# A change to a kernel

A Trainium2 kernel in raw Bass. Each change is traced through the code before it is run; then its result is given, and at the end why.

## The kernel

This version passes the check below. Parts that the changes do not touch are left out, as marked.

~~~python
import itertools
from contextlib import ExitStack
import numpy as np
import concourse.bass as bass
from concourse import mybir
F32 = mybir.dt.float32
F32R = mybir.dt.float32r
BF16 = mybir.dt.bfloat16
U8 = mybir.dt.uint8
U32 = mybir.dt.uint32
I32 = mybir.dt.int32
ALU = mybir.AluOpType
# ... lines 13 to 25 left out
BATCH = ((0, 2), (2, 5), (5, 8))
BLK = 256
def build(nc, x_in, gamma_h, wq_h, wkv_h, wo_h, ln_g, ln_b, wqkv, wo_l, rt_q, rt_kv,
          router_w, router_b, w1, b1, w2, b2, out):
    pe, act, dve, pool, sp = nc.tensor, nc.scalar, nc.vector, nc.gpsimd, nc.sync
    ROWS, N, D = x_in.shape
    E, _, FF = w1.shape
# ... lines 33 to 41 left out
    BT = BLK // P
    STRIDE = [(r1 - r0) * N + BLK for r0, r1 in BATCH]
    LEAST = [2 * (r1 - r0) * N // BLK for r0, r1 in BATCH]
    BLOCKS = [n + E - 1 for n in LEAST]
    SPARE = [E * n for n in STRIDE]
    FIRST = [0, BLOCKS[0], BLOCKS[0] + BLOCKS[1]]
    STEPS = sum(BLOCKS)
    MAXM = 2 * T * max(r1 - r0 for r0, r1 in BATCH)
    MAXB, MAXI = max(BLOCKS), max(r1 - r0 for r0, r1 in BATCH) * N // BLK
# ... lines 51 to 55 left out
    with ctx:
# ... lines 57 to 150 left out
        e_row = sb("e_row", [P, len(BATCH), E])
# ... lines 152 to 180 left out
        xin = [sb(f"xin{i}", [P, BT, D]) for i in range(4)]
# ... lines 182 to 185 left out
        block_e = [sb(f"block_e{n}", [P, MAXB], I32) for n in range(len(BATCH))]
        block_row = [sb(f"block_row{n}", [P, MAXB], I32) for n in range(len(BATCH))]
        pad_row = [sb(f"pad_row{n}", [P, E], I32) for n in range(len(BATCH))]
        st_off = top[0]
        wqkv_st = at("wqkv_st", [P, C, 3 * INNER], F32, st_off)
        hf = [sb(f"hf{i}", [P, BLK]) for i in range(NH)]
        yout = [sb(f"yout{i}", [P, BT, D]) for i in range(4)]
# ... lines 193 to 197 left out
        xb = [at(f"xb{i}", [P, T, D], F32, off) for i, off in enumerate((xt_off, xt_off + T * D * 4, y_off, yr_off + T * (D + 1) * 4))]
        zeros = at("zeros", [P, BT, D], F32, xt_off + 4 * TG * D * 4)
        assert 4 * TG * D + BT * D <= 2 * C * PADDED
        xh = [at(f"xh{i}", [P, C, BLK], F32, x1_off + (T * D + i * C * BLK) * 4) for i in range(3)]
        b2_st = at("b2_st", [E, D], F32, x1_off + (T * D + 3 * C * BLK) * 4)
# ... lines 203 to 210 left out
        lg_2, lrank_2, l2nd_2, place_1 = (at(name, [P, TG, E], F32, junk_off + 2 * TG * E * E * 2 + i * TG * E * 4)
                                          for i, name in enumerate(("lg_2", "lrank_2", "l2nd_2", "place_1")))
# ... lines 213 to 218 left out
        made_d = [nc.dram_tensor(f"made_d{n}", [BLOCKS[n] * BLK, D], F32, kind="Internal").ap() for n in range(len(BATCH))]
        spots_d = [nc.dram_tensor(f"spots_d{n}", [SPARE[n], D], F32, kind="Internal").ap() for n in range(len(BATCH))]
# ... lines 221 to 228 left out
        s_const, s_small, s_late, s_wld = sem("const"), sem("small_ld"), sem("late_ld"), [sem(f"w_ld{i}") for i in range(5)]
# ... lines 230 to 234 left out
        s_ax, s_lq, s_ra, s_exa, s_pos, s_tab, s_zero = sem("xa_turned"), sem("logits_left"), sem("route_a"), sem("exp2_a"), sem("spots"), sem("table"), sem("pads")
# ... lines 236 to 266 left out
        ROW_AT = (0, 6, 12, 18, 26, 33, 41, 49)
        SHARES = ROW_AT[-1] + 9
        def row_at(tau, after):
            return [r for r, t in enumerate(ROW_AT) if t + after == tau]
        def step_at(tau):
            return [tau - STEP0] if 0 <= tau - STEP0 < STEPS else []
        def batch_of(s_):
            return sum(s_ >= f for f in FIRST) - 1
        def batch_of_row(r):
            return [n for n, (r0, r1) in enumerate(BATCH) if r0 <= r < r1][0]
        def last_of_batch(r):
            return r == BATCH[batch_of_row(r)][1] - 1
        ROW0 = STEP0 + FIRST[2] + 1
        def at_ticks(*after):
            return {ROW0 + d: tuple(i for i, e in enumerate(after) if e == d) for d in after}
# ... lines 282 to 290 left out
        def tick_jobs(tau):
            jobs = [("aT", r, i) for i in range(4) for r in row_at(tau, 4 + i // 2)]
            jobs += [("alq", r, i) for r in row_at(tau, 6) for i in range(2)]
            jobs += [("alg", r, 0) for r in row_at(tau, 7)]
            jobs += [("apos", r, 0) for r in row_at(tau, 9)]
# ... lines 296 to 382 left out
            for s in range(10):
                for job in ffn_jobs(k, s, GROUPS - 1):
                    job_no[job] = len(job_no)
        def jbank(job):
            return 6 + job_no[job] % 2
        job_in_order = list(job_no)
        def left(job):
            kind, x, i = job
            if kind == "aT":
                return s_ax, 4 * x + i + 1
            if kind == "alq":
                return s_lq, 2 * x + i + 1
            if kind == "alg":
                return s_ra, NA * x + 1
            if kind == "apos":
                return s_pos, NPOS * x + 2
            if kind == "T":
                return s_xlo, 2 * x + i + 1
            if kind == "lg":
                return s_rt, NR * x + 2
            if kind == "gt":
                return s_gT, x + 1
            if kind == "bias":
                return s_ba, 2 * x + i + 1
            if kind == "zt":
                return s_xlf, 4 * x + i + 1
            if kind == "qkv":
                return s_qkv, 25 * x + i + 1
            if kind == "srow":
                return s_srow, 4 * x + i + 1
            if kind == "ga":
                return s_hin, 2 * x + i + 1
            if kind == "hp":
                return s_hp, 6 * x + i + 1
            return (s_ho, ST * (x // 10) + x % 10 - T + 1) if heavy_tile(x) else (s_x2, light_before(x + 1))
        def qkv_at(i):
            g, k = (0, i) if i < 13 else (1, i - 13)
            if k < 8:
                return g, 1 - k // 4, k % 4
            return g, 2, k - 8 + 5 * g
        def qkv_with(kind, n):
            if kind < 2:
                return (8, 21)[n] if kind == 0 else (4, 17)[n]
            return 9 + n if n < 5 else 17 + n
        NR = 17
        NA, NPOS, NTAB = 11, 6, 17
        NHOME = 4
        NRK = 1 + 2 * (4 * T - 2) + 2
        TILES = 10 * ROWS
        def light_before(n):
            return n // 10 * T + min(n % 10, T)
        def rank_count(b, r, t, half):
            n = 1
            for rr in range(2):
                for tt in range(T):
                    n += (tt > 0) + (tt < T - 1)
                    if (rr, tt, 0) == (r, t, half):
                        return b * NRK + n
                    n += 2
                    if (rr, tt, 1) == (r, t, half):
                        return b * NRK + n
                n += 1
        CONST = 22
        NADD = 2
        def sent(engine, n):
            for r in range(*BATCH[n]):
                engine.wait_ge(s_sc[r % 4], 32 * T * (r // 4 + 1))
        def made(engine, n):
            end = FIRST[n] + BLOCKS[n]
            for i in range(4):
                engine.wait_ge(s_bst[i], 16 * ((end - 1 - i) // 4 + 1))
        def sp_program():
            x_v = x_in.rearrange("b (t p) d -> b p t d", p=P)
            out_v = out.rearrange("b (t p) d -> b p t d", p=P)
            x2_v = [x.rearrange("(t p) d -> p t d", p=P) for x in x2_d]
            def half(v, k):
                return v[k // 2][:, (k % 2) * TG:(k % 2 + 1) * TG, :]
            def row_load(r):
                if r >= 4:
                    sp.wait_ge(s_sc[r % 4], 32 * T * (r // 4))
                sp.dma_start(xb[r % 4][:, :, :], x_v[r]).then_inc(s_xa[r % 4], 16)
            def pads(n, i):
# ... lines 465 to 471 stand in the diff
                n = batch_of(s_)
                if s_ == FIRST[n]:
                    sent(sp, n)
                    sp.wait_ge(s_zero, 16 * E * (n + 1))
                if s_ >= 4:
                    sp.wait_ge(s_bT, s_ - 3)
                row = value(sp, block_row[n][0:1, s_ - FIRST[n]:s_ - FIRST[n] + 1], 0, SPARE[n] - BLK)
                sp.dma_start(xin[s_ % 4][:, :, :], spots_d[n][bass.ds(row, BLK), :].rearrange("(p s) d -> p s d", s=BT)).then_inc(s_bld[s_ % 4], 16)
            def block_store(s_):
                n = batch_of(s_)
                row = (s_ - FIRST[n]) * BLK
                sp.wait_ge(s_by, s_ + 1)
                sp.dma_start(made_d[n][row:row + BLK, :].rearrange("(p s) d -> p s d", s=BT), yout[s_ % 4][:, :, :]).then_inc(s_bst[s_ % 4], 16)
            def ffn_load(k):
                if k >= 3:
                    sp.wait_ge(s_st[k % 3], 16 * (k // 3))
                else:
                    sp.wait_ge(s_ast[0 if k < 2 else 1], 16 * (ROWS // 2))
                sp.wait_ge(s_hadd, 16 * ST * (k // 2 + 1))
                sp.dma_start(xbs(k)[:, :, :], half(x2_v, k)).then_inc(s_ld[k % 3], 16)
            def ffn_store(k):
                sp.wait_ge(s_acc, 4 * E * (k + 1))
                sp.wait_ge(s_ba, 2 * (k + 1))
                sp.dma_start(half(out_v, k), xbs(k)[:, :, :]).then_inc(s_st[k % 3], 16)
            sp.dma_start(xb[0][:, 0:TG, :], x_v[0][:, 0:TG, :]).then_inc(s_xa0, 16)
            sp.dma_start(xb[0][:, TG:T, :], x_v[0][:, TG:T, :]).then_inc(s_xa[0], 16)
            sp.dma_start(rw_st[:, :, :], router_w.rearrange("(c p) n -> p c n", p=P)).then_inc(s_wld[0], 16)
            row_load(1)
            sp.dma_start(w1_st[:, 0, :, :], w1.rearrange("e (c p) f -> p c e f", p=P)[:, 0]).then_inc(s_wld[1], 16)
            sp.dma_start(w1_st[:, 1, :, :], w1.rearrange("e (c p) f -> p c e f", p=P)[:, 1]).then_inc(s_wld[2], 16)
            sp.dma_start(w2_st[:, :, :], w2.rearrange("e p n -> p e n")).then_inc(s_wld[3], 16)
# ... lines 503 to 519 stand in the diff
                    sp.dma_start(b2_all[:, :, :].rearrange("p e n -> p (e n)"), b2.rearrange("(a e) n -> a (e n)", a=1).broadcast_to([P, E * D])).then_inc(s_b2all, 16)
                if tau == 18:
                    sp.wait_ge(s_wlo, 6)
                    sp.dma_start(w1_d, w1_s[:, :, :, :, :].rearrange("p e w c f -> p (e w c f)").bitcast(F32)).then_inc(s_wst, 16)
                    for n in range(2):
                        sp.dma_start(w2_d[n], w2_s[n][:, :, :].rearrange("p e n -> p (e n)").bitcast(F32)).then_inc(s_wst, 16)
                    sp.dma_start(b2_d, b2_s[:, :].bitcast(F32)).then_inc(s_wst, 16)
                if tau == 74:
                    attn_load(0, x_v)
                if tau == 100:
                    sp.dma_start(wqh_s[:, :, :], wq_h.rearrange("(c p) n -> p c n", p=P)).then_inc(s_late, 16)
                    sp.dma_start(wol_s[:, :, :], wo_l.rearrange("(c p) n -> p c n", p=P)).then_inc(s_late, 16)
                if tau == 106:
                    sp.dma_start(wkvh_s[:, :, :], wkv_h.rearrange("(c p) n -> p c n", p=P)).then_inc(s_late, 16)
                    sp.dma_start(woh_s[:, :, :], wo_h.rearrange("(c p) n -> p c n", p=P)).then_inc(s_late, 16)
            sp.wait_ge(s_bh, STEPS)
            attn_load(1, x_v)
            def selected_load(b, r):
                sp.wait_ge(s_sct[r], 16 * T * (b + 1))
                if r == 0 and b > 0:
                    sp.wait_ge(s_pv, 40 * b)
                sp.dma_start(hrow[r][:, :, :], hs_d[r][0:NSEL, :].rearrange("(s p) d -> p s d", p=P)).then_inc(s_hld[r], 16)
            for b in range(ROWS + 1):
                if b > 0:
                    sp.wait_ge(s_x2, T * b)
                    sp.dma_start(x2_v[b - 1], x1[(b - 1) % 2][:, :, :]).then_inc(s_ast[(b - 1) % 2], 16)
                    if b + 1 < ROWS:
                        attn_load(b + 1, x_v)
                if b < ROWS:
                    selected_load(b, 0)
                    selected_load(b, 1)
                if b == ROWS - 1:
                    ffn_load(0)
                    ffn_load(1)
                    sp.wait_ge(s_wst, 16 * 4)
                    sp.dma_start(w1_2[:, :, :, :, :].rearrange("p e w c f -> p (e w c f)").bitcast(F32), w1_d).then_inc(s_wback, 16)
                    for n in range(2):
                        sp.dma_start(w2_2[n][:, :, :].rearrange("p e n -> p (e n)").bitcast(F32), w2_d[n]).then_inc(s_wback, 16)
                if b == ROWS:
                    sp.wait_ge(s_pv, 40 * (ROWS - 1) + LIGHT)
                    sp.dma_start(b2_2[:, :].bitcast(F32), b2_d).then_inc(s_b2back, 16)
                    ffn_load(2)
            for k in range(GROUPS):
                ffn_store(k)
                if k + 3 < GROUPS:
                    ffn_load(k + 3)
            for i in range(3):
                sp.wait_ge(s_st[i], 16 * ((GROUPS - 1 - i) // 3 + 1))
        def attn_load(b, x_v):
            if b >= 2:
                sp.wait_ge(s_ast[b % 2], 16 * (b // 2))
            sp.dma_start(x1[b % 2][:, :, :], x_v[b]).then_inc(s_ald[b % 2], 16)
        def value(engine, where, least, most):
            return nc.values_load(where, engines=[engine.engine], min_val=least, max_val=most,
                                  skip_runtime_bounds_check_because="the table is made from counts of tokens, which bound it")
        def pe_program():
            def mm3(o, w, x, start, stop):
                pe.matmul(o, w[0], x[0], start=start, stop=False)
                pe.matmul(o, w[1], x[0], start=False, stop=False)
                return pe.matmul(o, w[0], x[1], start=False, stop=stop)
            def claim(job):
                if job_no[job] >= 2:
                    pe.wait_ge(*left(job_in_order[job_no[job] - 2]))
                return jbank(job)
            def ffn_turn(k, pr):
                pe.wait_ge(s_norm[0], 2 * k + pr + 1)
                tb = claim(("T", k, pr))
                tp = view(tb, "p (c n) -> p c n", c=C)
                for j in range(2):
                    for c in range(C):
                        ins = pe.transpose(tp[:, c, j * P:(j + 1) * P], y_t_2[:, 2 * pr + j, c * P:(c + 1) * P], ident[:, :])
                ins.then_inc(s_full)
            def ffn_logits(k):
                pe.wait_ge(s_xlo, 2 * k + 2)
                tb = claim(("lg", k, 0))
                lgp = bank[tb][:, 0:TG * 2 * E].rearrange("p (t w e) -> p t w e", w=2, e=E)
                for j in range(TG):
                    col = HALO + (k % 2) * NG + j * P
# ... lines 598 to 685 left out
            def block_turn(s_):
# ... lines 687 to 690 left out
                for j in range(BT):
# ... lines 692 to 694 left out
            def block_hidden(s_):
# ... lines 696 to 699 left out
                for c in range(C):
                    ins = pe.matmul(bank[2 + s_ % 2][:, 0:BLK], w1_now[s_ % 2][:, c, :], xh[s_ % 3][:, c, :], start=(c == 0), stop=(c == C - 1))
                ins.then_inc(s_bh)
                n = batch_of(s_)
                if s_ == FIRST[n]:
                    pe.wait_ge(s_tab, NTAB * (n + 1))
                if s_ == 0:
                    pe.wait_ge(s_wld[3], 16)
                e_pe[s_] = value(pe, block_e[n][0:1, s_ - FIRST[n]:s_ - FIRST[n] + 1], 0, E - 1)
            e_pe = {}
            def block_out(s_):
                w = w2_st[:, bass.ds(e_pe[s_], 1), :].rearrange("p a n -> p (a n)")
# ... lines 712 to 714 left out
                for j in range(BT):
# ... lines 716 to 860 left out
            pe.wait_ge(s_const, CONST)
            for tau in range(TICKS):
                todo = tick_jobs(tau)
                for s_ in step_at(tau):
                    block_turn(s_)
                for s_ in step_at(tau - 3):
                    block_out(s_)
                for s_ in step_at(tau - 1):
# ... lines 869 to 889 left out
        def act_program():
# ... lines 891 to 956 left out
                    act.wait_ge(s_full, job_no["alq", r - 1, i // 2] + 1)
                act.activation(xa[i // 2][:, :, i % 2 * 2 * P:(i % 2 + 1) * 2 * P], view(jbank(job), "p (c n) -> p c n", c=C), ACT.Copy).then_inc(s_ax)
            def row_logits(r, h):
                job = ("alq", r, h)
                act.wait_ge(s_full, job_no[job] + 1)
                if r >= 1:
                    act.wait_ge(s_full, job_no["alg", r - 1, 0] + 1)
                act.activation(lgT[h][:, :], bank[jbank(job)][0:E, :], ACT.Copy).then_inc(s_lq)
            def block_x(s_):
                act.wait_ge(s_bT, s_ + 1)
                if s_ >= 3:
                    act.wait_ge(s_bh, s_ - 2)
                act.activation(xh[s_ % 3][:, :, :], view(s_ % 2, "p (c n) -> p c n", c=C), ACT.Copy).then_inc(s_bx)
            def w1_copy(s_):
                n = batch_of(s_)
                if s_ == FIRST[n]:
                    act.wait_ge(s_tab, NTAB * (n + 1))
                if s_ == 0:
                    act.wait_ge(s_wld[1], 16)
                    act.wait_ge(s_wld[2], 16)
                    act.wait_ge(s_wlo, 6 + 3 * C)
                e_act[s_] = value(act, block_e[n][0:1, s_ - FIRST[n]:s_ - FIRST[n] + 1], 0, E - 1)
                if s_ >= 2:
                    act.wait_ge(s_bh, s_ - 1)
                act.activation(w1_now[s_ % 2][:, :, :], w1_st[:, :, bass.ds(e_act[s_], 1), :].rearrange("p c a f -> p c (a f)"), ACT.Copy).then_inc(s_w1c)
            def block_gelu(s_):
                act.wait_ge(s_bh, s_ + 1)
                if s_ >= NH:
                    act.wait_ge(s_bo, s_ - NH + 1)
                act.activation(hf[s_ % NH][:, :], bank[2 + s_ % 2][:, 0:BLK], ACT.Gelu, bias=b1_s[:, bass.ds(e_act[s_], 1)]).then_inc(s_bge)
            e_act = {}
            def attn_y(p, q):
                b, g = divmod(p, 2)
                if q == 0:
                    act.wait_ge(s_rstd[1], p + 1)
                    act.wait_ge(s_comb, NADD * (T * b + (g + 1) * TG))
                    if b > 0:
                        act.wait_ge(s_yr, T * b)
                        act.wait_ge(s_dot, 2 * T * b)
                ins = act.activation(y_row[:, g * TG + q, :], x1[b % 2][:, g * TG + q, :], ACT.Identity,
                                     bias=stat[1]["nm"][:, q:q + 1], scale=stat[1]["rs"][:, q:q + 1])
                if q == TG - 1:
                    ins.then_inc(s_norm[1])
            def attn_z(p, q):
                b, g = divmod(p, 2)
                if q == 0:
                    act.wait_ge(s_rstd[2], p + 1)
                    act.wait_ge(s_norm[1], p + 1)
                    act.wait_ge(s_comb, NADD * (T * b + (g + 1) * TG))
                    if b > 0:
                        act.wait_ge(s_full, job_no["zt", b - 1, 3] + 1)
                ins = act.activation(z_row[:, g * TG + q, :], y_row[:, g * TG + q, :], ACT.Identity,
                                     bias=stat[2]["nm"][:, q:q + 1], scale=stat[2]["rs"][:, q:q + 1])
                if q % 2:
                    ins.then_inc(s_norm[2])
            def attn_yr(b, t):
                if t == 0:
                    act.wait_ge(s_dot, 2 * T * (b + 1))
                    act.wait_ge(s_rn, 5 * 2 * (b + 1))
                    if b > 0:
                        for r in range(2):
                            act.wait_ge(s_sct[r], 16 * T * b)
                act.activation(yr[:, t, 0:D], y_row[:, t, :], ACT.Copy, scale=rn[:, t // TG, t % TG:t % TG + 1]).then_inc(s_yr)
            def evac(kind, x, i):
                job = (kind, x, i)
                if kind == "op" and not heavy_tile(x) or kind in ("lg", "alg", "apos"):
                    return
                if kind == "T":
                    ffn_hi(x, i)
                    return
                if kind == "aT":
                    row_turned(x, i)
                    return
                if kind == "alq":
                    row_logits(x, i)
                    return
                act.wait_ge(s_full, job_no[job] + 1)
                pv = bank[jbank(job)]
                if kind == "zt":
                    if x == 0 and i == 0:
                        sent(act, len(BATCH) - 1)
                        act.wait_ge(s_zero, 16 * E * len(BATCH))
                    if 4 * x + i > 1:
                        act.wait_ge(s_xll, 4 * x + i - 1)
                    tp = view(jbank(job), "p (c n) -> p c n", c=C)
                    col = HALO + i * 2 * P
                    for c in range(C):
                        act.activation(xt[0][:, c, col:col + 2 * P], tp[:, c, :], ACT.Identity, bias=lnb_s[:, c:c + 1], scale=lng_s[:, c:c + 1])
                        ins = act.activation(xf_t[i % 2][:, c, :], tp[:, c, :], ACT.Identity, bias=lnb_s[:, c:c + 1], scale=lng_s[:, c:c + 1])
                    ins.then_inc(s_xlf)
                elif kind == "qkv":
                    if x == 0 and i == 0:
                        act.wait_ge(s_bh, STEPS)
                        act.wait_ge(s_wst, 16 * 4)
                    g, kk, n = qkv_at(i)
                    if kk == 0:
                        ins = act.activation(qT[:, n, g * NG:(g + 1) * NG], pv[:, :], ACT.Copy, scale=DH ** -0.5)
                    elif kk == 1:
                        ins = act.activation(kT[:, n, HALO + g * NG:HALO + (g + 1) * NG], pv[:, :], ACT.Copy)
                    else:
                        ins = act.activation(V[:, n, :], pv[:, :], ACT.Copy)
                    ins.then_inc(s_qkv)
                elif kind == "srow":
                    if x == 0 and i == 0:
                        act.wait_ge(s_by, STEPS)
                    if x > 0 and i == 0:
                        act.wait_ge(s_rk, NRK * x)
                    act.activation(srow[:, i // 2, (i % 2) * 512:(i % 2 + 1) * 512], pv[:, :], ACT.Copy).then_inc(s_srow)
                elif kind == "ga":
                    if x > 0:
                        act.wait_ge(s_full, job_no["hp", x - 1, 5] + 1)
                    for c in range(C):
                        ins = act.activation(hin[i][:, c, :], pv[:, c * NSEL:(c + 1) * NSEL], ACT.Copy, scale=gam_s[:, c:c + 1])
                    ins.then_inc(s_hin)
                elif kind == "hp":
                    if i < 4:
                        dst = hq if i < 2 else hk
                        act.activation(dst[:, 2 * (i % 2):2 * (i % 2) + 2, :], view(jbank(job), "p (j n) -> p j n", j=2), ACT.Copy,
                                       scale=DH ** -0.5 if i < 2 else 1.0).then_inc(s_hp)
                    else:
                        if i == 4:
                            act.wait_ge(s_tok, x + 1)
                        act.activation(hv[:, i - 4, :], pv[:, :], ACT.Copy).then_inc(s_hp)
                else:
                    n = x % 10 - T
                    if n == 0 and x >= 10:
                        act.wait_ge(s_hadd, 16 * ST * (x // 10))
                    act.activation(ho[:, n, :], pv[:, 0:D], ACT.Copy).then_inc(s_ho)
            def exps(j):
                n, hp = tile_at(j)
                if j >= 4:
                    act.wait_ge(s_rden, j - 3)
                light = n % 10 < T
                if not light:
                    act.wait_ge(s_tp, j - NP + 1)
                for h in range(2):
                    g = 2 * j + h
                    act.wait_ge(s_nm, g + 1)
                    src = prob[j % NP][:, h, :] if light else bank[g % NS][:, 0:KEYS]
                    act.activation(prob[j % NP][:, h, :], src, ACT.Exp, bias=nmax[:, j % 4, h:h + 1], scale=-1.0 if light else 1.0,
                                   accum_out=den[:, j % 4, h:h + 1]).then_inc(s_soft)
            def turned(j):
                if j % 2:
                    return
                act.wait_ge(s_tp, j + 1)
                if j >= 2:
                    act.wait_ge(s_pv, j - 1)
                act.activation(probT[j % 2][:, :, :], view(3 + j % 2, "p (a n) -> p a n", a=4), ACT.Copy).then_inc(s_pt[0])
            def values_left(n):
                act.wait_ge(s_pv, 40 * (n // 10) + 4 * (n % 10) + HP)
                if n >= 1:
                    act.wait_ge(s_full, job_no["op", n - 1, 0] + 1)
                act.activation(oT_s[:, :, :], view(5, "p (c n) -> p c n", c=HC), ACT.Copy).then_inc(s_oT)
            act.dma_start(rb_s[:, :], router_b.rearrange("(a n) -> a n", a=1).broadcast_to([P, E]), allow_slow_non_contiguous=True).then_inc(s_small, 16)
            act.dma_start(b1_s[:, :], b1.rearrange("e f -> f e"), allow_slow_non_contiguous=True).then_inc(s_small, 16)
            act.dma_start(b2_st[:, :], b2).then_inc(s_small, 16)
            act.dma_start(gam_s[:, :], gamma_h.rearrange("(c p) -> p c", p=P), allow_slow_non_contiguous=True).then_inc(s_small, 16)
            act.dma_start(lng_s[:, :], ln_g.rearrange("(c p) -> p c", p=P), allow_slow_non_contiguous=True).then_inc(s_small, 16)
            act.dma_start(lnb_s[:, :], ln_b.rearrange("(c p) -> p c", p=P), allow_slow_non_contiguous=True).then_inc(s_small, 16)
            act.dma_start(rt_s[:, 0, :], rt_q.rearrange("(a n) -> a n", a=1).broadcast_to([P, D]), allow_slow_non_contiguous=True).then_inc(s_small, 16)
            act.dma_start(rt_s[:, 1, :], rt_kv.rearrange("(a n) -> a n", a=1).broadcast_to([P, D]), allow_slow_non_contiguous=True).then_inc(s_small, 16)
            act.wait_ge(s_const, CONST)
            for tau in range(TICKS):
                for s_ in step_at(tau - 2):
                    block_gelu(s_)
                for s_ in step_at(tau):
                    w1_copy(s_)
                    block_x(s_)
                for r in row_at(tau, 2):
                    row_rstd(r)
                for h in range(2):
                    for r in row_at(tau, 3 + h):
# ... lines 1129 to 1175 left out
        def dve_program():
# ... lines 1177 to 1250 left out
            def row_spots(r):
                n = NPOS * r
                b = batch_of_row(r)
                job = ("apos", r, 0)
                so_far = e_row[:, b, :] if r == BATCH[b][0] else run[:, :]
# ... lines 1256 to 1260 left out
                if r == BATCH[b][0] and b > 0:
                    dve.wait_ge(s_tab, NTAB * b)
# ... lines 1263 to 1270 left out
            def batch_table(b):
                n, nb, ni = NTAB * b, BLOCKS[b], (STRIDE[b] - BLK) // BLK
                dve.wait_ge(s_pos, NPOS * BATCH[b][1])
                if b > 0:
                    dve.wait_ge(s_tab, n)
                dve.tensor_tensor(count[:, :], run[:, :], e_row[:, b, :], ALU.subtract).then_inc(s_tab)
                dve.tensor_copy(pad_row[b][:, :], run[:, :]).then_inc(s_tab)
                dve.wait_ge(s_tab, n + 1)
                dve.tensor_tensor(over[:, :, 0:ni], count[:, :].unsqueeze(2).broadcast_to([P, E, ni]), i_blk[:, 0:ni].unsqueeze(1).broadcast_to([P, E, ni]), ALU.is_gt).then_inc(s_tab)
                dve.wait_ge(s_tab, n + 3)
                dve.tensor_reduce(need[:, :], over[:, :, 0:ni], AX_X, ALU.add).then_inc(s_tab)
                dve.wait_ge(s_tab, n + 4)
                dve.tensor_tensor(shut[:, :, :], need[:, :].unsqueeze(1).broadcast_to([P, E, E]), lower_e[:, :, :], ALU.mult).then_inc(s_tab)
                dve.wait_ge(s_tab, n + 5)
                dve.tensor_reduce(ahead[:, :], shut[:, :, :], AX_X, ALU.add).then_inc(s_tab)
                dve.wait_ge(s_tab, n + 6)
                dve.tensor_tensor(until[:, :], ahead[:, :], need[:, :], ALU.add).then_inc(s_tab)
                dve.scalar_tensor_tensor(out=base_f[:, 0:E], in0=ahead[:, :], scalar=-float(BLK), in1=e_row[:, b, :], op0=ALU.mult, op1=ALU.add).then_inc(s_tab)
                dve.memset(base_f[:, E:E + 1], float(SPARE[b] - BLK * LEAST[b])).then_inc(s_tab)
                dve.wait_ge(s_tab, n + 9)
                dve.tensor_tensor(jump[:, :], base_f[:, 1:E + 1], base_f[:, 0:E], ALU.subtract).then_inc(s_tab)
                dve.tensor_tensor(passed[:, 0:nb, :], i_row[:, 0:nb].unsqueeze(2).broadcast_to([P, nb, E]), until[:, :].unsqueeze(1).broadcast_to([P, nb, E]), ALU.is_ge).then_inc(s_tab)
                dve.wait_ge(s_tab, n + 11)
                dve.tensor_tensor(jumps[:, 0:nb, :], passed[:, 0:nb, :], jump[:, :].unsqueeze(1).broadcast_to([P, nb, E]), ALU.mult).then_inc(s_tab)
                dve.wait_ge(s_tab, n + 12)
                dve.tensor_reduce(block_f[:, 1, 0:nb], jumps[:, 0:nb, :], AX_X, ALU.add).then_inc(s_tab)
                dve.tensor_reduce(block_f[:, 0, 0:nb], passed[:, 0:nb, 0:E - 1], AX_X, ALU.add).then_inc(s_tab)
                dve.wait_ge(s_tab, n + 14)
                dve.tensor_copy(block_e[b][:, 0:nb], block_f[:, 0, 0:nb]).then_inc(s_tab)
                dve.scalar_tensor_tensor(out=block_f[:, 1, 0:nb], in0=block_f[:, 1, 0:nb], scalar=base_f[:, 0:1], in1=i_blk[:, 0:nb], op0=ALU.add, op1=ALU.add).then_inc(s_tab)
                dve.wait_ge(s_tab, n + 16)
                dve.scalar_tensor_tensor(out=block_row[b][:, 0:nb], in0=passed[:, 0:nb, E - 1], scalar=0.5, in1=block_f[:, 1, 0:nb], op0=ALU.is_lt, op1=ALU.mult).then_inc(s_tab)
            def batch_homes(b):
                n = NHOME * b
                k0, k1 = BATCH[b]
                m = (k1 - k0) * 2 * T
                v = spot_f[:, k0:k1, :, :].rearrange("p k c t -> p (k c t)")
                dve.wait_ge(s_tab, NTAB * (b + 1))
# ... lines 1309 to 1318 left out
            def block_left(s_):
                n = batch_of(s_)
                if s_ == FIRST[n]:
                    dve.wait_ge(s_tab, NTAB * (n + 1))
                if s_ == 0:
                    dve.wait_ge(s_b2all, 16)
                e = value(dve, block_e[n][0:1, s_ - FIRST[n]:s_ - FIRST[n] + 1], 0, E - 1)
# ... lines 1326 to 1328 left out
                dve.tensor_tensor(yout[s_ % 4][:, :, :], view(4 + s_ % 2, "p (t n) -> p t n", t=BT),
                                  b2_all[:, bass.ds(e, 1), :].broadcast_to([P, BT, D]), ALU.add).then_inc(s_by)
# ... lines 1331 to 1537 left out
            dve.wait_ge(s_const, CONST)
            for tau in range(TICKS):
                for s_ in step_at(tau - 4):
                    block_left(s_)
                for h in range(2):
                    for r in row_at(tau, h):
# ... lines 1544 to 1546 left out
                for r in row_at(tau, 10):
                    row_spots(r)
                    if last_of_batch(r):
                        batch_table(batch_of_row(r))
                for r in row_at(tau, 8):
                    row_route(r)
                for r in row_at(tau, 2):
                    row_shift(r)
                for r in row_at(tau, 12):
                    if last_of_batch(r):
                        batch_homes(batch_of_row(r))
# ... lines 1558 to 1577 left out
            made(dve, len(BATCH) - 1)
# ... lines 1579 to 1612 left out
        def pool_program():
# ... lines 1614 to 1656 left out
            def send(r, i):
# ... lines 1658 to 1661 left out
                pool.indirect_dma_start(spots_d[batch_of_row(r)], bass.IndirectOffsetOnAxis(spot[:, r, c, t:t + 1], 0), xb[r % 4][:, t, :], None).then_inc(s_sc[r % 4], 16)
# ... lines 1663 to 1667 left out
            def fetch(b, i):
                t, c = divmod(i, 2)
                n = batch_of_row(b)
                if i == 0:
                    pool.wait_ge(s_home, NHOME * (n + 1))
                    made(pool, n)
                    if b > 0:
                        pool.wait_ge(s_yr, T * b)
                        pool.wait_ge(s_dot, 2 * T * b)
                        pool.wait_ge(s_norm[2], 4 * b)
                        pool.wait_ge(s_full, job_no["zt", b - 1, 3] + 1)
                    else:
                        pool.wait_ge(s_wlo, 6 + 3 * C)
                part = (y_row, z_row)[c]
                pool.indirect_dma_start(part[:, t, :], None, made_d[n], bass.IndirectOffsetOnAxis(home[:, b, c, t:t + 1], 0)).then_inc(s_got[i], 16)
            def xl_lo(b, i):
                job = ("zt", b, i)
                pool.wait_ge(*left(job))
                col = HALO + i * 2 * P
                pool.tensor_tensor(xt[1][:, :, col:col + 2 * P], xf_t[i % 2][:, :, :], xt[0][:, :, col:col + 2 * P].bitcast(F32), ALU.subtract).then_inc(s_xll)
            def scatter(b, r, t):
                pool.wait_ge(s_place, 2 * b + r + 1)
                pool.wait_ge(s_yr, T * b + t + 1)
                if b > 0:
                    pool.wait_ge(s_hld[r], 16 * b)
                if b + t + r == 0:
                    pool.wait_ge(s_num, 1)
                pool.indirect_dma_start(hs_d[r], bass.IndirectOffsetOnAxis(place[:, b % 2, r, t:t + 1], 0), yr[:, t, :], None).then_inc(s_sct[r], 16)
            def heavy_add(b, kk):
                pool.wait_ge(s_ho, ST * (b + 1))
                pool.wait_ge(s_tok, b + 1)
                pool.wait_ge(s_ast[b % 2], 16 * (b // 2 + 1))
                if b + kk > 0:
                    pool.wait_ge(s_hadd, 16 * (ST * b + kk))
                pool.indirect_dma_start(x2_d[b], bass.IndirectOffsetOnAxis(token[:, b, kk:kk + 1], 0), ho[:, kk, :], None, compute_op=ALU.add).then_inc(s_hadd, 16)
            def prob_norm(j):
                pool.wait_ge(s_rden, j + 1)
                pool.tensor_tensor(prob[j % NP][:, :, :], prob[j % NP][:, :, :], rden[:, j % 4, :].unsqueeze(2).broadcast_to([P, 2, KEYS]), ALU.mult).then_inc(s_pn)
            n = 0
            pool.memset(ones[:], 1.0).then_inc(s_const)
            pool.memset(b2_s[:].bitcast(F32), 0.0).then_inc(s_const)
            pool.memset(ident[:], 0.0).then_inc(s_const)
            pool.memset(later[:], 0.0).then_inc(s_const)
            pool.memset(not_later[:], 1.0).then_inc(s_const)
            pool.memset(lower_e[:], 1.0).then_inc(s_const)
            pool.memset(minus_half, -0.5).then_inc(s_const)
            pool.memset(euler, float(np.e)).then_inc(s_const)
            pool.memset(mask[:], 0.0).then_inc(s_const)
            pool.memset(eps_a[:], LN_EPS)
            pool.iota(token_i[:, :], pattern=[[P, T]], base=0, channel_multiplier=1).then_inc(s_const)
            pool.iota(block_e[0][:, :], pattern=[[1, MAXB]], base=0, channel_multiplier=0)
            pool.iota(block_e[1][:, :], pattern=[[BLK, MAXB]], base=0, channel_multiplier=0)
            for n_ in range(len(BATCH)):
                pool.iota(block_row[n_][:, 0:E], pattern=[[STRIDE[n_], E]], base=0, channel_multiplier=0)
            for part in chosen:
                pool.memset(part[:], 0.0)
            pool.memset(zeros[:], 0.0).then_inc(s_const)
            pool.wait_ge(s_const, 11)
            pool.tensor_copy(i_row[:, :], block_e[0][:, :]).then_inc(s_const)
            pool.tensor_copy(i_blk[:, :], block_e[1][:, :]).then_inc(s_const)
            for n_ in range(len(BATCH)):
                ins = pool.tensor_copy(e_row[:, n_, :], block_row[n_][:, 0:E])
            ins.then_inc(s_const)
            pool.wait_ge(s_const, 14)
            pool.affine_select(out=ident[:, :], in_=ident[:, :], compare_op=ALU.not_equal, fill=1.0, base=0, pattern=[[-1, P]], channel_multiplier=1).then_inc(s_const)
            pool.affine_select(out=later[:, :], in_=later[:, :], compare_op=ALU.is_ge, fill=1.0, base=0, pattern=[[-1, P]], channel_multiplier=1).then_inc(s_const)
            pool.affine_select(out=not_later[:, :], in_=not_later[:, :], compare_op=ALU.is_ge, fill=0.0, base=0, pattern=[[-1, P]], channel_multiplier=1).then_inc(s_const)
            pool.affine_select(out=lower_e[:, :, :], in_=lower_e[:, :, :], compare_op=ALU.is_ge, fill=0.0, base=-1, pattern=[[1, E], [-1, E]], channel_multiplier=0).then_inc(s_const)
            pool.wait_ge(s_const, 18)
            pool.memset(mask[0:WIN, :, 3 * WIN:KEYS], MASKED).then_inc(s_const)
            pool.wait_ge(s_const, 19)
            pool.memset(mask[0:WIN, 0, 0:WIN], MASKED).then_inc(s_const)
            pool.wait_ge(s_const, 20)
            pool.memset(mask[WIN:P, :, 0:WIN], MASKED).then_inc(s_const)
            pool.wait_ge(s_const, 21)
            pool.memset(mask[WIN:P, 2, 3 * WIN:KEYS], MASKED).then_inc(s_const)
            pool.wait_ge(s_const, CONST)
            for tau in range(TICKS):
                for i in range(2 * T):
                    for r in row_at(tau, 11 + i // 3):
                        send(r, i)
                if tau == ROW0 - 2:
                    sent(pool, len(BATCH) - 1)
                    pool.wait_ge(s_zero, 16 * E * len(BATCH))
                    for part in xt:
                        pool.memset(part[:, :, 0:HALO].bitcast(F32), 0.0)
                        ins = pool.memset(part[:, :, HALO + N:PADDED].bitcast(F32), 0.0)
                    ins.then_inc(s_xhalo)
                for i in GOT0.get(tau, ()):
                    fetch(0, i)
                    pause(2 * T * ROWS + i)
                for q in STAT10.get(tau, ()):
                    if q % TG == TG - 1:
                        rstd(1, q // TG, q // TG)
                for q in STAT20.get(tau, ()):
                    if q % TG == TG - 1:
                        rstd(2, q // TG, 2 * (q // TG))
                        row_norm(q // TG)
                for i in ZT0.get(tau - 1, ()):
                    xl_lo(0, i)
            pool.wait_ge(s_bh, STEPS)
            pool.tensor_copy(yr[:, :, D], token_i[:, :]).then_inc(s_num)
            pool.wait_ge(s_wst, 16 * 4)
            pool.memset(kT[:, :, 0:HALO], 0.0).then_inc(s_halo)
            pool.memset(kT[:, :, HALO + N:PADDED], 0.0).then_inc(s_halo)
            for u in slots():
                if is_item(u - 1):
                    prob_norm(u - 1)
                for b, kk in due(u, hadd_slot, ST):
                    heavy_add(b, kk)
                if u == TAIL + 5:
                    pool.wait_ge(s_pv, 40 * (ROWS - 1) + 32)
                    pool.memset(gT_2[:].bitcast(F32), 0.0).then_inc(s_gz)
                if u == LAST + 18:
                    rstd(0, 0, 0)
                if u == LAST + 26:
                    exp2nd(0)
                if u in EARLY.values():
                    ffn_hl((u - SLOTS * ROWS) // 2)
                for b, i in due(u, got_slot, 2 * T):
                    if b > 0:
                        fetch(b, i)
                for b, i in due(u, scatter_slot, 2 * T):
                    scatter(b, i // T, i % T)
                for b, q in due(u, stat1_slot, T):
                    if b > 0 and q % TG == TG - 1:
                        p = 2 * b + q // TG
                        rstd(1, p, p)
                for b, q in due(u, stat2_slot, T):
                    if b > 0 and q % TG == TG - 1:
                        p = 2 * b + q // TG
                        rstd(2, p, 2 * p)
                        row_norm(p)
                for b, i in due(u - 1, zt_slot, 4):
                    if b > 0:
                        xl_lo(b, i)
            for k in range(GROUPS):
                ffn_group(k, GROUPS - 1)
        pe_program()
        act_program()
        dve_program()
        pool_program()
        sp_program()
        nc.all_engine_barrier()
_INS = ["L0_attn_x", "L0_attn_gamma_h", "L0_attn_wq_h", "L0_attn_wkv_h", "L0_attn_wo_h", "L0_attn_ln_g", "L0_attn_ln_b",
        "L0_attn_wqkv_l", "L0_attn_wo_l", "L0_attn_rt_q", "L0_attn_rt_kv", "L0_ffn_router_w", "L0_ffn_router_b",
        "L0_ffn_W1", "L0_ffn_b1", "L0_ffn_W2", "L0_ffn_b2"]
def kernel(**inputs):
    import concourse.bacc as bacc
    from concourse.bass_utils import run_bass_kernel_spmd
    nc = bacc.Bacc("TRN2", target_bir_lowering=False, num_devices=1)
    arrays, args = {}, []
    for name in _INS:
        a = np.ascontiguousarray(inputs[name])
        arrays[f"in_{name}"] = a
        args.append(nc.dram_tensor(f"in_{name}", a.shape, mybir.dt.from_np(a.dtype), kind="ExternalInput").ap())
    shape = arrays["in_L0_attn_x"].shape
    args.append(nc.dram_tensor("out_0", shape, F32, kind="ExternalOutput").ap())
    build(nc, *args)
    r = run_bass_kernel_spmd(nc, [arrays], core_ids=[0])
    return r.results[0]["out_0"]
~~~

## The check

Each version is built for the chip and then run in the instruction-level simulator with its race detector on. The run must end, and the outputs must be finite and agree with the reference within bounds. A version can fail by a data race, a semaphore race, a deadlock, NaN or inf, wrong values, a read of memory that it has not written, or a refusal by the build. The simulator fills memory that was never written with NaN and refuses most reads of bytes that still belong to an earlier tile.

## Change 1, to the kernel above

~~~diff
--- before.py
+++ after.py
@@ -465,7 +465,7 @@
                 if n == 0 and i == 0:
                     sp.wait_ge(s_const, CONST)
                 sp.wait_ge(s_tab, NTAB * (n + 1))
-                for e in range(E // 2 * i, E // 2 * (i + 1)):
+                for e in range(E // 4 * i, E // 4 * (i + 1)):
                     row = value(sp, pad_row[n][0:1, e:e + 1], 0, SPARE[n] - BLK)
                     sp.dma_start(spots_d[n][bass.ds(row, BLK), :].rearrange("(p s) d -> p s d", s=BT), zeros[:, :, :]).then_inc(s_zero, 16)
             def block_load(s_):
@@ -503,17 +503,16 @@
             row_load(2)
             row_load(3)
             for tau in range(TICKS):
+                for s_ in step_at(tau + 3):
+                    block_load(s_)
                 for s_ in step_at(tau - 5):
                     block_store(s_)
-                for s_ in step_at(tau + 3):
-                    block_load(s_)
                 for r in row_at(tau + 5, 0):
                     if r >= 4:
                         row_load(r)
-                for i in range(2):
-                    for r in row_at(tau, 12 + i):
-                        if last_of_batch(r):
-                            pads(batch_of_row(r), i)
+                for i in range(4):
+                    for r in [r for n, (_, r) in enumerate(BATCH) if ROW_AT[r - 1] + 12 + (i if n else i // 2) == tau]:
+                        pads(batch_of_row(r - 1), i)
                 if tau == 8:
                     sp.dma_start(wqkv_st[:, :, :], wqkv.rearrange("(c p) n -> p c n", p=P)).then_inc(s_wld[4], 16)
                 if tau == 10:
~~~

### Trace

1. Hunks.
- Hunk 1: `pads(n, i)` covers `E // 4` experts instead of `E // 2`. It touches `pad_row[n]`, `zeros`, `spots_d[n]`, `s_zero`.
- Hunk 2a: `block_load` moves ahead of `block_store` in each SP tick (`xin`, `s_bT`, `s_bld`; `yout`, `s_by`, `s_bst`).
- Hunk 2b: pads become four parts, with new ticks chosen from `BATCH` ends.

2. Sizes. `w1_st[:, 0]` and `[:, 1]` give C=2, so D=256. Heads write 512-wide pieces and `srow` has two of them, so N=1024 and T=8. LEAST is 16, 24, 24. E comes from `w1.shape`, whose values are not shown, and `STEP0` is on a left-out line. Loads issued at `tau == 106` need TICKS above 106, and `range(10)` per FFN group fits 8+2, so E=8 is the likely value. Then BLOCKS = 23, 31, 31, FIRST = 0, 23, 54, STEPS = 85.

3. Does each expert get a pad exactly once? With E=8 the ranges are 0-1, 2-3, 4-5, 6-7. That is 8 DMAs per batch, adding 128 to `s_zero`, equal to `16 * E`. A value of E not divisible by 4 would fall short; E=4 and E=8 both divide.

4. When do the parts run? The comprehension binds r to the batch end: 2, 5, 8. `ROW_AT[r - 1]` is 6, 26, 49. Batch 0 uses `i // 2`: ticks 18, 18, 19, 19, the same as the old two halves. Batch 1: 38, 39, 40, 41 (old 38, 39). Batch 2: 61 to 64 (old 61, 62). `batch_of_row(r - 1)` gives 0, 1, 2. The comprehension's n and r are its own, and the outer i is a local read, so names resolve.

5. Can a wait stand on SP ahead of the pads that satisfy it? `block_load` at `FIRST[n]` has `sp.wait_ge(s_zero, 16 * E * (n + 1))`, issued at tick STEP0-3+FIRST[n], before pads within a tick. The old program also had load ahead of pads and ran, so batch 0 demands STEP0-3 ≥ 20, that is STEP0 ≥ 23. Batch 1's load is then at tick ≥ 43, after 41. Batch 2's is at ≥ 74, after 64. With E=4, FIRST[1]=19 and the tick would be STEP0+16, needing STEP0 ≥ 26; the size evidence in step 2 speaks against that case, but the line is left out.

6. Does pad data still come from finished writes? `sp.wait_ge(s_tab, NTAB * (n + 1))` stays before every part and covers `tensor_copy(pad_row[b]...)`. Part 0 of batch 0 keeps the CONST wait, covering the `zeros` memset. Parts 1 to 3 follow it on SP's sequencer, where the wait has passed.

7. Can `s_zero` be met by the wrong increments? SP waits 128 before issuing batch 1 pads and 256 (tick ≥ 43) before batch 2 pads (tick 61), so no later batch's increment fills an earlier count. All waits are for the total of the pads issued by then (128, 256, 384), so each pad's full 16 is in, which the Trainium skill's DMA page says is when all its data has landed. ACT and Pool wait for 384, the total.

8. Do pads collide with sends in `spots_d[n]`? Pad rows start at `run`, the end of the sent tokens, and span 256 rows; STRIDE leaves BLK spare per expert. Pads and sends never relied on mutual order, and each batch has its own tensor. Issuing them later changes no address.

9. Does load-first make a cycle? At one tick SP issues load s, then store s-8. Load s waits `s_bT ≥ s-3`, that is turn s-4. On PE, that turn follows out s-8, which needs bank 4+s%2 freed by left s-10; `yout` reuse there needs store s-14. Stores through s-9 are already issued, so five stores of slack remain. Example s=20: turn 16, left 10, store 6; stores to 11 are out.

10. Batch starts: load 23 (tick ≥ 43) also waits for batch 1 sends. DVE computes those spots by tick 36, having done at most left 36-4-23=9 (as STEP0 ≥ 23), which needs store 5. SP has issued stores to about 14. Load 54 waits on DVE tick 59, at most left 32, store 28; stores to about 45 are out. No circle.

11. Buffer reuse: `xin[s_ % 4]` is still guarded by turn s-4, and `yout[s_ % 4]` is read only after `s_by ≥ s+1`. The store and load touch different tensors. `row_load` keeps its place after load and before pads; its ticks 21, 28, 36, 44 wait on sends finished in Pool ticks 16, 22, 28, 34.

12. Late consumers: Pool waits for 384 at ROW0-2, tick ≥ 76, before clearing the halos in `xt`, whose region holds `zeros`. SP's last pads at 64 depend on table 3 from DVE tick 59 and no Pool work beyond row 7 sends.

13. Forecast: a pass is expected. The riskiest point is the batch 1 pad at tick 41 against SP's own `s_zero` wait, closed by the tick ≥ 43 of `block_load(FIRST[1])`; the hidden E and `STEP0` leave residual doubt toward a deadlock.

Verdict before the run: it passes the check (chance of passing: 88 in 100).

### Result

The version passed the check. It also gave the right result on a Trainium2 chip.

## Why change 1 passed

A near version failed with a data race:

~~~text
RaceCondition: Single-core race (core 0)
READ(block_row0_175) without proper synchronization with prior op WRITE(block_row0_175) which is DVE instruction #109, but this READ is only synchronized with DVE instructions through #92.
Prior Instruction I-20513 : DVE TensorScalarPtr wait:S[table]>=16 out=[dt.int32@block_row0_175_set:[[31, 128], [1, 23]]] in=[dt.float32@passed_156_set+7:[[248, 128], [8, 23]], 0.5, dt.float32@block_f_160_set+31:[[62, 128], [1, 23]]] op0=AluOpType.is_lt reverse0=False op1=AluOpType.mult reverse1=False apply_transpose=False is_tensor_scalar_addr=False is_scalar_tensor_tensor=True is_tensor_tensor_scan=False negate_second_output=False  update:S[table]++1
[cut]
~~~

From that version to this one:

~~~diff
--- before.py
+++ after.py
@@ -462,8 +462,16 @@
                     sp.wait_ge(s_sc[r % 4], 32 * T * (r // 4))
                 sp.dma_start(xb[r % 4][:, :, :], x_v[r]).then_inc(s_xa[r % 4], 16)
+            def pads(n, i):
+                if n == 0 and i == 0:
+                    sp.wait_ge(s_const, CONST)
+                sp.wait_ge(s_tab, NTAB * (n + 1))
+                for e in range(E // 4 * i, E // 4 * (i + 1)):
+                    row = value(sp, pad_row[n][0:1, e:e + 1], 0, SPARE[n] - BLK)
+                    sp.dma_start(spots_d[n][bass.ds(row, BLK), :].rearrange("(p s) d -> p s d", s=BT), zeros[:, :, :]).then_inc(s_zero, 16)
             def block_load(s_):
                 n = batch_of(s_)
                 if s_ == FIRST[n]:
                     sent(sp, n)
+                    sp.wait_ge(s_zero, 16 * E * (n + 1))
                 if s_ >= 4:
                     sp.wait_ge(s_bT, s_ - 3)
@@ -503,4 +511,7 @@
                     if r >= 4:
                         row_load(r)
+                for i in range(4):
+                    for r in [r for n, (_, r) in enumerate(BATCH) if ROW_AT[r - 1] + 12 + (i if n else i // 2) == tau]:
+                        pads(batch_of_row(r - 1), i)
                 if tau == 8:
                     sp.dma_start(wqkv_st[:, :, :], wqkv.rearrange("(c p) n -> p c n", p=P)).then_inc(s_wld[4], 16)
@@ -1024,4 +1035,5 @@
                     if x == 0 and i == 0:
                         sent(act, len(BATCH) - 1)
+                        act.wait_ge(s_zero, 16 * E * len(BATCH))
                     if 4 * x + i > 1:
                         act.wait_ge(s_xll, 4 * x + i - 1)
@@ -1736,4 +1748,5 @@
                 if tau == ROW0 - 2:
                     sent(pool, len(BATCH) - 1)
+                    pool.wait_ge(s_zero, 16 * E * len(BATCH))
                     for part in xt:
                         pool.memset(part[:, :, 0:HALO].bitcast(F32), 0.0)
~~~

`block_load` reads `block_row[n]` through `value(sp, ...)`, but holds no wait on `s_tab`. `sent(sp, n)` only proves that the sends have landed, and they depend on `row_spots`, which runs before `batch_table`. The table order comes from `sp.wait_ge(s_tab, NTAB * (n + 1))` in `pads`, which SP must pass before `block_load(FIRST[n])`.

The change moves those calls. Each batch's first part keeps its old tick (18, 38, 61), and the last parts fall at 19, 41 and 64. The first load of a batch comes after them, at 20, 43 and 74 at the earliest. It also waits for `16 * E * (n + 1)` on `s_zero`, which the pads alone raise.

The near version has neither `pads` nor the `s_zero` wait. Its message names the last write of the table: `wait:S[table]>=16`, `update:S[table]++1`, the 17th increment of `NTAB = 17`, into `block_row0`. The read is ordered only through DVE #92; the gap of 17 to #109 likely is the table itself. The reader is likely SP in `block_load`, since the message does not print it. The deciding rule comes from the code and the message: landed sends do not order a read of the table written after their offsets.

The trace in hindsight. The forecast was right. Step 5 decided it, by placing every pad before the first load of its batch. Step 6 is incomplete: it follows `s_tab` only to `pad_row`, and no step follows it to the `block_row` read, the access the near version lost. Step 7 orders the `s_zero` waits before later pads with "tick ≥ 43" against tick 61; a lower bound does not prove that, and the hidden `STEP0` would. Steps 2 and 5 rested on a guessed E and the hidden `STEP0`, and step 9 on left-out PE lines. The message settles E = 8 (248 / 31) and BLOCKS[0] = 23; the pass settles the feared hang.

To carry over. When work that carries a wait is moved or split on a queue, list every later read on that queue that relies on the wait, not only the moved work's own reads. Here the `s_tab` wait inside `pads` also guards the `block_row` read in `block_load`.
